# A change to a kernel

A Trainium2 kernel in raw Bass. Each change is traced through the code before it is run; then its result is given, and at the end why.

## The inputs

From the reference program:

~~~python
kernel_name = 'mk_gnn_resnorm_d2_gnn_r8_f4b518'
~~~

The reference program's inputs, by name, type and shape:

~~~text
x: float32 [6250, 160]
src: int32 [100000]
dst: int32 [100000]
edge_attr_10: float32 [100000, 10]
edge_attr_32: float32 [100000, 32]
edge_attr_4: float32 [100000, 4]
node_vec1: float32 [6250, 1]
L0_gnn_W1: float32 [64, 8, 64]
L0_gnn_W2: float32 [32, 8, 64]
L0_gnn_W3: float32 [64, 8, 32]
L0_gnn_W4: float32 [32, 8, 32]
L0_gnn_Wm: float32 [160, 160]
L0_gnn_bm: float32 [160]
L0_gnn_Wu: float32 [320, 160]
L0_gnn_bu: float32 [160]
L1_gnn_W_si0: float32 [64, 64]
L1_gnn_W_si1: float32 [32, 32]
L1_gnn_W_l1_0: float32 [64, 64]
L1_gnn_W_l1_1: float32 [32, 32]
L1_gnn_W_l2_00: float32 [64, 64]
L1_gnn_W_l2_10: float32 [32, 64]
L1_gnn_W_l2_01: float32 [64, 32]
L1_gnn_W_l2_11: float32 [32, 32]
L1_gnn_W_fc1: float32 [10, 100]
L1_gnn_W_fc2: float32 [100, 192]
~~~

## The kernel

This version passes the check below. Parts that the changes do not touch are left out, as marked.

~~~python
import math
from contextlib import ExitStack
import concourse.bass as bass
from concourse import mybir
F32 = mybir.dt.float32
I32 = mybir.dt.int32
BF16 = mybir.dt.bfloat16
ALU = mybir.AluOpType
ACT = mybir.ActivationFunctionType
AX = mybir.AxisListType
P = 128
NODES, EDGES = 6250, 100000
BLOCKS = 50
NODE_ROWS = BLOCKS * P
TILES = 784
PAD_NODE = NODES
CHUNK = 16
CHUNKS = TILES // CHUNK
BATCH = 4
BATCHES = TILES // BATCH
ENTRY = 6
FIELD = 8
PAIRS = TILES // 2
WINDOW = 4
SPAN = 40
FAST_BLOCKS = -(-NODES // P)
TPB = 4
BLOCK_EDGES = TPB * P
EDGE_BLOCKS = TILES // TPB
# ... lines 30 to 46 left out
S, V, D = 64, 32, 160
ROWS = 18
SLOTS = ROWS * P
LEAST = 14 * P
NB = 32
GW = NB * D
MW = D + 1
RW = D + 2
# ... lines 55 to 57 left out
K1 = 1.0 / math.sqrt(S * 8) / math.sqrt(2.0)
K2 = 1.0 / (math.sqrt(3.0) * math.sqrt(V * 8)) / math.sqrt(2.0)
K3 = 1.0 / math.sqrt(S * 8) / math.sqrt(2.0)
K4 = 1.0 / math.sqrt(V * 8) / math.sqrt(2.0)
class Chain:
    def __init__(self, eng, sem, base=0):
        self.eng, self.sem, self.base, self.n = eng, sem, base, 0
    def step(self, ins):
        self.n += 1
        return ins.then_inc(self.sem, 1)
    def settle(self):
        self.eng.wait_ge(self.sem, self.base + self.n)
    def link(self, ins):
        self.step(ins)
        self.settle()
def unrolled(eng, tiles, unroll, *stages, at_body=None):
    most = max(lead for lead, _ in stages)
    for step in range(-most, 0):
# ... lines 76 to 78 left out
    for step in range(tiles):
# ... lines 80 to 84 left out
def skewed(eng, tiles, unroll, *stages):
    most = max(lead for lead, _ in stages)
    loops = (tiles - max(most, 1)) // unroll
    for step in range(-most, 0):
# ... lines 89 to 95 left out
    for step in range(loops * unroll, tiles):
# ... lines 97 to 113 left out
def build_program(nc, t, out):
    ctx = ExitStack()
    with ctx:
# ... lines 117 to 120 left out
        def sem(name, where=ctx):
            return where.enter_context(nc.semaphore(name))
# ... lines 123 to 125 left out
        v.sb, v.ps, v.sem = sb, ps, sem
        v.products = dram("products", (FAST_BLOCKS * P, GW))
        v.sums0 = [dram(f"sums0_{r}", (TABLE_ROWS, MW)) for r in range(COPIES)]
        v.placed = dram("placed", (FAST_BLOCKS * SLOTS + TILES * P, RW))
# ... lines 130 to 132 left out
        v.length_parts = nc.dram_tensor("length_parts", (30, TILES * P + TAIL), BF16).ap()
        v.ring_places = nc.dram_tensor("ring_places", (1, BATCHES * ENTRY), I32).ap()
        v.near_rows = nc.dram_tensor("near_rows", (1, TILES * P), BF16).ap()
# ... lines 136 to 143 left out
        v.w_tail = sb("w_tail", [97, D])
        v.w_nodes = sb("w_nodes", [P, 320])
# ... lines 146 to 150 left out
        v.w_post = sb("w_post", [P, 480])
        v.slot = sb("slot", [P, BLOCKS * CHUNK], I32)
        v.local = sb("local", [P, TILES])
        v.bucket = sb("bucket", [P, BLOCKS * CHUNK])
        v.before = sb("before", [P, P])
        v.earlier = sb("earlier", [P, CHUNK, CHUNK])
        v.held = [sb(f"held{k}", [P, FAST_BLOCKS]) for k in range(2)]
        v.src_col = sb("src_col", [P, TILES])
        v.dst_col = sb("dst_col", [P, TILES])
        v.src_int = sb("src_int", [P, TILES], I32)
        v.dst_int = sb("dst_int", [P, TILES], I32)
        v.quarter_node = sb("quarter_node", [P, WINDOW])
# ... lines 163 to 179 left out
def front_phase(nc, t, v):
    with ExitStack() as local:
        sb = lambda name, shape, dt=F32: v.sb(name, shape, dt, local)
# ... lines 183 to 188 stand in the diff
        TILE_RING = 16
        SLOT_SETS = 4
        SET = 8
        SPREADS = 3
        IDS_LEAD = 6
        UNIT = NB // 2
        UNITS = 2 * FAST_BLOCKS
        RING = 5
        RING_QUADS = RING * UNIT
        WRAP = WINDOW - 1
        PARTS6 = 6
        ring = sb("quad_ring", [P, RING_QUADS + WRAP, D])
        work = sb("front_work", [P, 64 * P])
        features = [work[:, 4 * P * h:4 * P * h + 4 * P].rearrange("p (a b) -> p a b", b=P) for h in range(4)]
        spread = [work[:, 16 * P * (1 + g):16 * P * (2 + g)].rearrange("p (j e) -> p j e", j=WINDOW) for g in range(SPREADS)]
        opening = work[:, 16 * P:64 * P]
        grid = opening[0:CHUNKS, 0:16 * P].bitcast(I32).rearrange("c (j e) -> c j e", j=CHUNK)
        falls = opening[0:CHUNKS, 16 * P:32 * P]
        near = opening[0:CHUNKS, 32 * P:40 * P].bitcast(BF16).rearrange("c (j e) -> c j e", j=CHUNK)
        tile_first = v.src_col[:].bitcast(I32)
        bucket_int = work[:, 0:TILES].bitcast(I32)
        local_int = work[:, 8 * P:8 * P + TILES].bitcast(I32)
# ... lines 211 to 213 left out
        wa, wb = sb("w_first", [P, 512]), sb("w_second", [P, 256])
        alone = [[sb(f"x_alone{k}{m}", [P, P]) for m in range(4)] for k in range(2)]
        g = [sb(f"g{k}", [P, NB, D]) for k in range(2)]
# ... lines 217 to 220 left out
        zeros = sb("zeros", [P, TAIL_ROWS * RW // P])
        fc1_all = sb("fc1_all", [96, 100])
# ... lines 223 to 236 left out
        least, most, base, over, quad = (small[:, n, :] for n in range(5))
        lowest, highest = sb("lowest", [CHUNKS, CHUNK]), sb("highest", [CHUNKS, CHUNK])
        turns = sb("turns", [CHUNKS, 1, 20])
        laps = sb("laps", [CHUNKS, CHUNK, 20])
        ints = sb("ints", [CHUNKS, 3, CHUNK], I32)
        chunk = sb("chunk", [CHUNKS, 1])
        quarter = sb("quarter", [P, 1], I32)
# ... lines 244 to 250 stand in the diff
        v.counted = counted = sem("r_counted")
        ranks_full, held_ready, rank_chain, tie_chain = sem("ranks_full"), sem("held_ready"), sem("r_rank_chain"), sem("r_tie_chain")
        loaded, scaled, fc1_split, merged, cleared = sem("loaded"), sem("scaled"), sem("fc1_split"), sem("merged"), sem("cleared")
        grid_in, firsts_in, iotas, chain_sem = sem("grid_in"), sem("firsts_in"), sem("iotas"), sem("w_chain")
# ... lines 255 to 257 left out
        v.quads_in = quads_in = [sem(f"quads_in{n}") for n in range(RING)]
# ... lines 259 to 263 left out
        v.edges_in = edges_in = [sem(f"edges_in{k}") for k in range(4)]
        v.scattered = scattered = [sem(f"scattered{k}") for k in range(TILE_RING)]
        v.ones_set = ones_set = sem("ones_set")
# ... lines 267 to 277 stand in the diff
                pool.memset(v.ones[:], 1.0).then_inc(filled, 1)
                pool.memset(v.ones2[:], 1.0)
                pool.iota(v.count_row[:], [[1, P]], base=0, channel_multiplier=0, allow_small_or_imprecise_dtypes=True)
                pool.iota(course[:], [[MEAN_NODES, EDGE_BLOCKS]], base=0, channel_multiplier=0, allow_small_or_imprecise_dtypes=True)
                for lap in range(lap_of(EDGE_BLOCKS - 1) + 1):
                    in_lap = [b for b in range(EDGE_BLOCKS) if lap_of(b) == lap]
                    pool.memset(origin[:, in_lap[0]:in_lap[-1] + 1], float(lap * LAP_NODES))
                pool.iota(lowest[:], [[UNIT, 2], [0, 8]], base=-UNIT, channel_multiplier=2 * UNIT, allow_small_or_imprecise_dtypes=True)
                pool.iota(turns[:].rearrange("c a b -> c (a b)"), [[RING_QUADS, 20]], base=RING_QUADS, channel_multiplier=0, allow_small_or_imprecise_dtypes=True)
                pool.iota(v.dump_before[:], [[0, P]], base=DUMP, channel_multiplier=1,
                          allow_small_or_imprecise_dtypes=True).then_inc(filled, 1)
                pool.memset(v.before[:], 1.0).then_inc(filled, 1)
                pool.memset(v.earlier[:], 1.0).then_inc(filled, 1)
                pool.wait_ge(filled, 5)
                pool.affine_select(out=v.ident[:], in_=v.ident[:], compare_op=ALU.not_equal, fill=1.0,
                                   base=0, pattern=[[-1, P]], channel_multiplier=1).then_inc(filled, 1)
                pool.affine_select(out=v.dump_before[:], in_=v.dump_before[:], compare_op=ALU.is_gt, fill=0.0,
                                   base=0, pattern=[[-1, P]], channel_multiplier=1).then_inc(filled, 1)
                pool.affine_select(out=v.before[:], in_=v.before[:], compare_op=ALU.is_gt, fill=0.0,
                                   base=0, pattern=[[1, P]], channel_multiplier=-1).then_inc(filled, 1)
                pool.affine_select(out=v.earlier[:], in_=v.earlier[:], compare_op=ALU.is_gt, fill=0.0,
                                   base=0, pattern=[[1, CHUNK], [-1, CHUNK]], channel_multiplier=0).then_inc(filled, 1)
                pool.iota(quarter[:], [[0, 1]], base=0, channel_multiplier=1)
# ... lines 301 to 333 stand in the diff
                      (v.w_out0[:], t["w_out0"]), (v.w_out1[:], t["w_out1"]), (v.fc1[:], t["fc1"]), (v.fc2[:], t["fc2"]),
                      (v.dst_int[:], t["dst_cols"]), (v.a_col[:], t["a_cols"]),
                      (v.w_nodes[0:S, 0:128], t["w_node0"]), (v.w_nodes[64:96, 128:192], t["w_node1"]),
                      (v.w_nodes[96:128, 192:256], t["w_node1"]), (v.w_nodes[96:128, 256:320], t["w_node1"]),
                      (v.w_post[0:S, 0:64], t["w_out0"][0:S, :]), (v.w_post[64:96, 64:96], t["w_out1"][S:96, :]),
                      (v.w_post[96:128, 96:128], t["w_out1"][S:96, :]), (v.w_post[0:S, 192:224], t["w_out1"][0:S, :]),
                      (v.w_post[64:96, 128:192], t["w_out0"][S:96, :]), (v.w_post[0:S, 320:352], t["w_out1"][0:S, :]),
                      (v.w_post[96:128, 224:288], t["w_out0"][S:96, :]), (v.w_post[0:S, 352:384], t["w_out1"][0:S, :]),
                      (v.w_post[96:128, 384:416], t["w_out1"][S:96, :]), (v.w_post[96:128, 416:480], t["w_out0"][S:96, :])]
        late_loads += [(fc1_all[32 * j + 10 * i:32 * j + 10 * i + 10, :], t["fc1"]) for j in range(3) for i in range(3)]
        STARTS_AT = 6
        assert len(late_loads) <= CHUNKS - 8
        with nc.Block() as block:
            @block.sync
            def _(sp):
                def load_x(b):
                    if b >= 2:
                        sp.wait_ge(units_full, (b - 2) * PARTS6 + PARTS6)
                    at = slice(b * P, b * P + P)
                    one, two, three, four = alone[b % 2]
                    sp.dma_start(one[0:64, :], t["x_t"][0:64, at]).then_inc(x_in[b % 2], 16)
                    sp.dma_start(two[64:96, :], t["x_t"][64:96, at]).then_inc(x_in[b % 2], 16)
                    sp.dma_start(three[96:128, :], t["x_t"][96:128, at]).then_inc(x_in[b % 2], 16)
                    sp.dma_start(four[64:96, :], t["x_t"][128:160, at]).then_inc(x_in[b % 2], 16)
# ... lines 358 to 362 left out
                    sp.dma_start(id_rows[h][:], v.near_rows[:, edges]).then_inc(edges_in[h], 16)
                    sp.dma_start(features[h][0:32, :, :].rearrange("p a b -> p (a b)"), t["e32_t"][:, edges]).then_inc(edges_in[h], 16)
# ... lines 365 to 377 stand in the diff
                        if batch < BATCHES:
                            load_batch(batch)
                        if h == 2 and c + 4 < FAST_BLOCKS:
                            load_x(c + 4)
# ... lines 382 to 386 left out
                for k in range(TILE_RING):
                    sp.wait_ge(scattered[k], 16 * (TILES // TILE_RING))
            @block.gpsimd
            def _(pool):
                def scatter(i, k):
# ... lines 392 to 395 left out
                        pool.wait_ge(slots_taken, tile // SET + 1)
                    if tile % 2 == 0:
# ... lines 398 to 409 stand in the diff
                words = {}
                OF_RING = "a place is a quad between 0 and UNITS * UNIT less the ring's laps before it, a column 0 or D"
# ... lines 412 to 417 left out
                def unit(b, j):
                    if b >= FAST_BLOCKS:
# ... lines 420 to 425 stand in the diff
                        pe.wait_ge(units_taken, n - 1)
                    if j < 4:
                        last = pe.matmul(into[:], xs[j][:], wa[:], start=True, stop=True)
                    else:
                        m = 2 * (j - 4)
                        pe.matmul(into[:, 0:256], xs[m][:], wb[:], start=True, stop=True)
                        last = pe.matmul(into[:, 256:512], xs[m + 1][:], wb[:], start=True, stop=True)
                    last.then_inc(units_full, 1)
                def rank(b):
                    if b >= FAST_BLOCKS:
                        return
                    pe.wait_ge(counted, b + 1)
                    if b:
                        pe.wait_ge(held_ready, b)
                        pe.wait_ge(rank_chain, b * 7)
                    pe.matmul(p_rank[:, 0:FAST_BLOCKS], v.before[:], count[:], start=True, stop=False)
                    pe.matmul(p_rank[:, 0:FAST_BLOCKS], v.ones[:], v.held[b % 2][:], start=False, stop=True).then_inc(ranks_full, 1)
# ... lines 443 to 451 left out
                def expand(i, k):
                    pair = i * (CHUNK // 2) + k
                    batch, bank_now = pair // 2, p_pair[pair % len(p_pair)]
                    if pair == 0:
# ... lines 456 to 464 stand in the diff
                        load_words(batch + 1)
                    pe.wait_ge(built, batch + 1)
                    if pair >= len(p_pair):
                        pe.wait_ge(copied, pair - len(p_pair) + 1)
                    for n in range(2):
                        q = pair % 2 * 2 + n
                        slot = nc.s_assert_within(words[batch][q] & (2 ** FIELD - 1), 0, RING_QUADS - 1, skip_runtime_bounds_check_because=OF_RING)
                        for j in range(WINDOW - 1):
                            pe.matmul(bank_now[:, n * D:n * D + D], spread[batch % SPREADS][:, j, q * P:q * P + P],
                                      ring[:, bass.ds(slot + j, 1), :].rearrange("p a b -> p (a b)"), start=(n == 0 and j == 0), stop=False)
                    m = pair % 2
                    slot = nc.s_assert_within(words[batch][2 * m] >> FIELD, 0, RING_QUADS + WRAP - 1, skip_runtime_bounds_check_because=OF_RING)
                    column = nc.s_assert_within(words[batch][2 * m + 1] >> FIELD, 0, D, skip_runtime_bounds_check_because=OF_RING)
                    pe.matmul(bank_now[:, bass.ds(column, D)], spread[batch % SPREADS][:, WINDOW - 1, m * P:m * P + P],
                              ring[:, bass.ds(slot, 1), :].rearrange("p a b -> p (a b)"), start=False, stop=True).then_inc(expanded, 1)
                def produce(i, k):
# ... lines 481 to 491 stand in the diff
                pe.wait_ge(units_taken, FAST_BLOCKS * PARTS6)
                violations = bank[0]
# ... lines 494 to 496 left out
                for m, (m0, m1) in enumerate(((0, P), (P, MW))):
# ... lines 498 to 508 left out
            def _(act):
                def take_unit(b, j):
                    if b >= FAST_BLOCKS:
# ... lines 512 to 517 stand in the diff
                    eight = full[:].rearrange("p (h b c) -> p h b c", h=2, c=V)
                    if j < 4:
                        last = act.copy(into[:, 8 * j:8 * j + 8, 0:S], full[:].rearrange("p (b c) -> p b c", c=S))
                    elif j == 4:
                        for c in range(3):
                            act.copy(into[:, 8 + 8 * c:16 + 8 * c, S + 32 * c:S + 32 * c + 32], eight[:, 0, :, :])
                        last = act.copy(into[:, 0:8, S:S + 32], eight[:, 1, :, :])
                    else:
                        act.copy(into[:, 0:8, S + 32:S + 64], eight[:, 0, :, :])
                        last = act.copy(into[:, 0:8, S + 64:S + 96], eight[:, 1, :, :])
                    last.then_inc(units_taken, 1)
# ... lines 529 to 543 stand in the diff
                    h = batch % 4
                    act.wait_ge(edges_in[h], batch // 4 * 32 + 32)
                    for n in range(1, 4):
                        last = act.copy(features[h][32 * n:32 * n + 32, :, :], features[h][0:32, :, :])
                    last.then_inc(features_spread, 1)
                def copy_pair(i, k):
# ... lines 550 to 553 left out
                            act.wait_ge(scattered[at + n], 16 * (tile // TILE_RING))
                        act.copy(message[:, at:at + BATCH, MW:RW], v.local[:, tile:tile + BATCH].unsqueeze(2))
                    act.wait_ge(expanded, pair + 1)
# ... lines 557 to 588 stand in the diff
                    tables.link(dve.tensor_tensor(laps[:], quad.unsqueeze(2).broadcast_to([CHUNKS, CHUNK, 20]), turns[:].broadcast_to([CHUNKS, CHUNK, 20]), ALU.is_ge))
                    tables.link(dve.tensor_reduce(over, laps[:], AX.X, ALU.add))
                    tables.link(dve.scalar_tensor_tensor(ints[:, 2, :], over, float(-RING_QUADS), quad, ALU.mult, ALU.add))
                    tables.link(dve.tensor_tensor(over, most, base, ALU.subtract))
                    tables.link(dve.tensor_scalar(long[:], over, float(4 * WINDOW - 5), None, ALU.is_gt))
# ... lines 594 to 600 left out
                    tables.link(dve.tensor_tensor(fourth[:, 0, :], fourth[:, 0, :], of_pair[:, :, 0], ALU.add))
                    tables.link(dve.tensor_scalar(fourth[:, 0, :], fourth[:, 0, :], float(WINDOW - 1), None, ALU.add))
                    tables.step(dve.scalar_tensor_tensor(in_entry(0), of_batch(0), float(2 ** FIELD), of_tile(0), ALU.mult, ALU.add))
                    tables.link(dve.tensor_copy(fourth[:, 1, :], second))
                    tables.step(dve.scalar_tensor_tensor(in_entry(1), of_batch(1), float(D * 2 ** FIELD), of_tile(1), ALU.mult, ALU.add))
                    tables.settle()
                    dve.tensor_scalar(entry[:, :, BATCH:ENTRY], of_batch(1), float(P), None, ALU.mult).then_inc(tables_ready, 1)
                def nears():
                    dve.tensor_tensor(near, grid, ints[:, 1, :].unsqueeze(2).broadcast_to([CHUNKS, CHUNK, P]), ALU.subtract).then_inc(near_ready, 1)
                    tables.link(dve.tensor_scalar(quarter[:], quarter[:], 5, None, ALU.logical_shift_right))
                    tables.link(dve.tensor_copy(quarter_f[:], quarter[:]))
                    for j in range(WINDOW):
                        tables.step(dve.tensor_scalar(v.quarter_node[:, j:j + 1], quarter_f[:], float(4 * j), None, ALU.add))
                def steps_down():
                    nodes = grid.rearrange("c j e -> c (j e)")
                    tables.step(dve.tensor_tensor(falls[:, 0:CHUNK * P - 1], nodes[:, 0:CHUNK * P - 1], nodes[:, 1:], ALU.is_gt))
                    tables.link(dve.tensor_tensor(fall[:, 0:1], nodes[:, CHUNK * P - 1:], next_first[:], ALU.is_gt))
                    tables.link(dve.tensor_reduce(fall[:, 1:2], falls[:, 0:CHUNK * P - 1], AX.X, ALU.max))
                    tables.link(dve.tensor_tensor(fall[:, 2:3], fall[:, 0:1], fall[:, 1:2], ALU.add))
                def misfits():
                    tables.step(dve.tensor_scalar(small[:, 7, :], base, 0.25, None, ALU.mult))
                    tables.link(dve.tensor_tensor(over, most, base, ALU.subtract))
                    tables.link(dve.tensor_tensor(small[:, 5, :], small[:, 7, :], quad, ALU.subtract))
                    tables.link(dve.tensor_tensor(small[:, 5, :], small[:, 5, :], small[:, 5, :], ALU.mult))
                    tables.link(dve.tensor_scalar(small[:, 6, :], over, float(4 * WINDOW - 1), 0.0, ALU.subtract, ALU.max))
                    tables.link(dve.tensor_tensor(small[:, 7, :], small[:, 5, :], small[:, 6, :], ALU.add))
                    of_pair = long[:].rearrange("c (p q) -> c p q", q=2)
                    tables.link(dve.tensor_tensor(fourth[:, 2, :], of_pair[:, :, 0], of_pair[:, :, 1], ALU.mult))
                    tables.link(dve.tensor_reduce(fourth[:, 3, 0:1], fourth[:, 2, :], AX.X, ALU.add))
                    tables.link(dve.tensor_reduce(chunk[:, 0:1], small[:, 7, :], AX.X, ALU.add))
                    tables.link(dve.tensor_tensor(chunk[:, 0:1], chunk[:, 0:1], fourth[:, 3, 0:1], ALU.add))
                def block_bases():
                    dve.wait_ge(firsts_in, 16)
                    tables.step(dve.tensor_copy(v.block_base[:, 1:], tile_first.rearrange("p (b j) -> p b j", j=TPB)[:, 1:, 0]))
# ... lines 635 to 637 left out
                    tables.step(dve.tensor_scalar(steps[:, EDGE_BLOCKS - 1:], v.block_base[:, EDGE_BLOCKS - 1:], -1.0, float(NODES - 1), ALU.mult, ALU.add))
                    tables.link(dve.tensor_tensor(course[:], course[:], v.block_base[:], ALU.subtract))
                    tables.step(dve.tensor_scalar(beyond[:, 0, :], steps[:], float(SUB - 1), None, ALU.is_gt, ALU.add, accum_out=excess[:, 0:1]))
                    tables.link(dve.tensor_tensor(course[:], course[:], course[:], ALU.mult))
                    dve.tensor_scalar(beyond[:, 1, :], course[:], float(DRIFT * DRIFT), None, ALU.is_gt, ALU.add, accum_out=excess[:, 1:2]).then_inc(excess_ready, 1)
                def weights():
                    dve.wait_ge(loaded, 16 * len(late_loads))
                    dve.tensor_copy(v.src_col[:], v.src_int[:])
                    dve.tensor_copy(v.dst_col[:], v.dst_int[:])
                    for weight, k in ((v.w_nodes[0:S, 0:128], 1.0 / math.sqrt(S)), (v.w_nodes[S:P, 128:320], 1.0 / math.sqrt(V)),
                                      (v.w_out0, 0.125 / math.sqrt(96.0)), (v.w_out1, 0.125 / math.sqrt(96.0)),
                                      (v.fc1, math.sqrt(2.0 / 10.0)), (v.fc2, 0.1),
                                      (fc1_all, math.sqrt(2.0 / 10.0)), (v.w_post, 0.125 / math.sqrt(96.0))):
                        whole = weight[:, :]
# ... lines 652 to 654 left out
                def weight_parts():
                    dve.tensor_copy(fc1_part[0][:], fc1_all[:]).then_inc(fc1_split, 1)
                    for n in range(1, 3):
                        dve.wait_ge(fc1_split, 2 * n - 1)
                        dve.tensor_tensor(fc1_all[:], fc1_all[:], fc1_part[n - 1][:], ALU.subtract).then_inc(fc1_split, 1)
                        dve.wait_ge(fc1_split, 2 * n)
                        dve.tensor_copy(fc1_part[n][:], fc1_all[:]).then_inc(fc1_split, 1)
# ... lines 662 to 664 left out
                def tally(b):
                    if b >= FAST_BLOCKS:
                        return
                    own = v.bucket[:, b * CHUNK:b * CHUNK + CHUNK]
                    if b:
                        dve.wait_ge(rank_chain, b * 5)
                    chain = Chain(dve, tie_chain, b * 7)
                    chain.step(dve.tensor_tensor(hot[:], own.unsqueeze(1).broadcast_to([P, FAST_BLOCKS, CHUNK]),
                                                 v.count_row[:, 0:FAST_BLOCKS].unsqueeze(2).broadcast_to([P, FAST_BLOCKS, CHUNK]), ALU.is_equal))
                    chain.link(dve.tensor_tensor(ties[:], own.unsqueeze(2).broadcast_to([P, CHUNK, CHUNK]),
                                                 own.unsqueeze(1).broadcast_to([P, CHUNK, CHUNK]), ALU.is_equal))
                    dve.tensor_reduce(count[:], hot[:], AX.X, ALU.add).then_inc(counted, 1)
                    chain.link(dve.tensor_tensor(ties[:], ties[:], v.earlier[:], ALU.mult))
                    for w in (8, 4, 2):
                        chain.link(dve.tensor_tensor(ties[:, :, 0:w], ties[:, :, 0:w], ties[:, :, w:2 * w], ALU.add))
                    chain.step(dve.tensor_tensor(tied[:], ties[:, :, 0:1].rearrange("p a b -> p (a b)"), ties[:, :, 1:2].rearrange("p a b -> p (a b)"), ALU.add))
                    assert chain.n == 7
                def settle_places(b):
                    if not 0 <= b < FAST_BLOCKS:
                        return
                    k = b % 2
                    chain = Chain(dve, rank_chain, b * 7)
                    dve.wait_ge(ranks_full, b + 1)
                    dve.wait_ge(tie_chain, b * 7 + 7)
                    dve.wait_ge(counted, b + 1)
                    dve.tensor_tensor(v.held[1 - k][:], v.held[k][:], count[:], ALU.add).then_inc(held_ready, 1)
                    if b == TAILS_CLEAR:
                        dve.tensor_copy(held_early[:], v.held[k][:])
                    chain.link(dve.tensor_tensor(picked[:], hot[:].rearrange("p a t -> p t a"),
                                                 p_rank[:, 0:FAST_BLOCKS].unsqueeze(1).broadcast_to([P, CHUNK, FAST_BLOCKS]), ALU.mult))
                    chain.link(dve.tensor_reduce(ahead[:], picked[:], AX.X, ALU.add))
                    chain.link(dve.tensor_tensor(place[:], ahead[:], tied[:], ALU.add))
                    at = slice(b * CHUNK, b * CHUNK + CHUNK)
                    chain.step(dve.tensor_scalar(full[:], place[:], float(SLOTS), 1.0e6, ALU.is_ge, ALU.mult))
                    chain.link(dve.scalar_tensor_tensor(ahead[:], v.bucket[:, at], float(SLOTS), place[:], ALU.mult, ALU.add))
                    chain.link(dve.tensor_tensor(ahead[:], ahead[:], full[:], ALU.max))
                    chain.step(dve.scalar_tensor_tensor(v.slot[:, at], spare_row[:], float(b * CHUNK * P), ahead[:], ALU.add, ALU.min))
                    assert chain.n == 7
                def build(i, h):
# ... lines 704 to 718 left out
                    for j in range(WINDOW - 1):
                        dve.scalar_tensor_tensor(spread[batch % SPREADS][:, j, :], p_node[h % 2][:], v.quarter_node[:, j:j + 1], flat, ALU.is_equal, ALU.mult)
                    for m in range(2):
                        edges = bass.ds(longer[m] + 2 * P * m, P)
                        last = dve.scalar_tensor_tensor(spread[batch % SPREADS][:, WINDOW - 1, m * P:m * P + P], p_node[h % 2][:, edges],
                                                        v.quarter_node[:, WINDOW - 1:WINDOW], flat[:, edges], ALU.is_equal, ALU.mult)
                    last.then_inc(built, 1)
# ... lines 726 to 745 stand in the diff
                unrolled(dve, BATCHES, 4, (0, build), (0, between))
                sums = Chain(dve, chain_sem, tables.n)
                dve.wait_ge(held_summed, 1)
                sums.step(dve.tensor_scalar(misfit[:, 0:1], bank[0][0:FAST_BLOCKS, 16:17], float(SLOTS), 0.0, ALU.subtract, ALU.max))
                sums.link(dve.tensor_scalar(misfit[:, 1:2], bank[0][0:FAST_BLOCKS, 16:17], -1.0, float(LEAST), ALU.mult, ALU.add))
                sums.link(dve.tensor_scalar(misfit[:, 2:3], misfit[:, 1:2], 0.0, None, ALU.max))
                sums.link(dve.tensor_scalar(misfit[:, 4:5], bank[0][0:FAST_BLOCKS, 17:18], float(LEAST), 0.0, ALU.subtract, ALU.max))
                sums.link(dve.tensor_tensor(misfit[:, 5:6], misfit[:, 0:1], misfit[:, 2:3], ALU.add))
                dve.tensor_tensor(misfit[:, 3:4], misfit[:, 5:6], misfit[:, 4:5], ALU.add).then_inc(misfit_ready, 1)
                dve.wait_ge(merged, 1)
                dve.tensor_copy(v.wmu_a[:], bank[1][:, 0:D])
                dve.tensor_copy(v.w_tail[0:33, :], bank[2][0:33, 0:D])
# ... lines 758 to 761 left out
def normalise(dve, act_wait, chain, raw, stats, outs, signal, passed):
# ... lines 763 to 770 left out
    chain.settle()
def layer0(nc, t, v):
    with ExitStack() as local:
# ... lines 774 to 777 left out
        rows = [big[:, NB * k:NB * k + NB, :] for k in range(2)]
        placed_rows = [flat[:, ROWS * RW * k:ROWS * RW * (k + 1)].rearrange("p (j d) -> p j d", d=RW) for k in range(N)]
        tables = [flat[:, COPIES * MW * k:COPIES * MW * (k + 1)].rearrange("p (r d) -> p r d", d=MW) for k in range(N)]
        work = v.sb("work", [P, 64 * P], F32, local)
        hot = [work[:, ROWS * P * k:ROWS * P * (k + 1)].rearrange("p (j n) -> p j n", n=P) for k in range(2)]
        same = work[:, 0:4 * P].rearrange("p (a b) -> p a b", b=P)
# ... lines 784 to 788 left out
        PIECE = 10 * (TILES * P + TAIL) // P // PIECES
        apart = work[:, 2 * ROWS * P:2 * ROWS * P + 5 * PIECE]
        piece = [apart[:, PIECE * k:PIECE * k + PIECE] for k in range(2)]
        part = [[apart[:, 2 * PIECE + PIECE // 2 * (3 * k + n):2 * PIECE + PIECE // 2 * (3 * k + n + 1)].bitcast(BF16) for n in range(3)] for k in range(2)]
        e = v.sb("e", [P, U, NB], F32, local)
# ... lines 794 to 814 left out
        zeroed, cleared, quads_before = v.quads_in[3], v.quads_in[4], 16 * 19
# ... lines 816 to 847 left out
        with nc.Block() as block:
# ... lines 849 to 877 left out
            def slow_sync(sp):
# ... lines 879 to 882 left out
                with sp.Fori(0, TILES // U) as i:
                    for k in range(U):
# ... lines 885 to 887 left out
                        sp.dma_start(targets[:, k, :], t["src_rows"][bass.ds(tile, 1), :].broadcast_to([P, P])).then_inc(edges_in[k], 16)
                sp.wait_ge(scatter_done, done_before + U + TILES)
# ... lines 890 to 894 left out
            def slow_gpsimd(pool):
                pool.wait_ge(cleared, quads_before + 16 * 3 * COPIES)
                pool.sem_inc(scatter_done, U)
                def gather(i, k):
# ... lines 899 to 902 left out
                    pool.indirect_dma_start(rows[k % 2].rearrange("p b d -> p (b d)"), None, v.products[:, :],
                                            bass.IndirectOffsetOnAxis(source_idx[k][:, 0:1], 0)).then_inc(rows_in[k], 16)
                def scatter(i, k):
# ... lines 906 to 908 left out
                    pool.indirect_dma_start(v.sums0[k][:, :], bass.IndirectOffsetOnAxis(target_idx[k][:, 0:1], 0),
                                            total[:, k, :], None, compute_op=ALU.add).then_inc(scattered[k], 16)
                    pool.wait_ge(scattered[k], i * 16 + placed_before + 16)
                    pool.sem_inc(scatter_done, 1)
                with pool.Fori(0, TILES // U) as i:
# ... lines 914 to 937 left out
            def nodes_vector(dve, fast):
# ... lines 939 to 952 left out
                def select(i, k):
# ... lines 954 to 956 left out
                    for g in range(3):
                        part = slice(6 * g, 6 * g + 6)
                        last = dve.tensor_tensor(hot[k % 2][:, part, :], v.count_row[:].unsqueeze(1).broadcast_to([P, 6, P]),
                                                 placed_rows[k][:, part, RW - 1:RW].broadcast_to([P, 6, P]), ALU.is_equal)
                    last.then_inc(chosen, 1)
                def measure(i, k):
# ... lines 963 to 965 left out
                    chain.link(dve.scalar_tensor_tensor(raw[k][:], x[k][:], 2.0, p_h[k % 2], ALU.mult, ALU.add))
# ... lines 967 to 970 left out
                def norm(i, k):
# ... lines 972 to 979 left out
                    chain.settle()
                    dve.sem_inc(xn_ready, 1)
                def finish(i, k):
# ... lines 983 to 991 left out
                    dve.scalar_tensor_tensor(own[:, 0:S], out[:, S:128], a, xn_parts[k][:, 0:S], ALU.mult, ALU.add)
                    dve.scalar_tensor_tensor(own[:, S:D].rearrange("p (c i) -> p i c", i=3), parts[:, :, V:64], a,
                                             xn_parts[k][:, S:D].rearrange("p (i c) -> p i c", i=3), ALU.mult, ALU.add).then_inc(outs_ready, 1)
# ... lines 995 to 1003 left out
            def slow_vector(dve):
# ... lines 1005 to 1008 left out
                with dve.Fori(0, TILES // U) as i:
                    for k in range(U):
# ... lines 1011 to 1017 left out
                        chain.link(dve.tensor_reduce(dup[:, k:k + 1], scratch[:, k, :], AX.X, ALU.max))
                        chain.step(dve.tensor_tensor(target_idx[k][:], dup[:, k:k + 1], v.src_col[:, bass.ds(tile, 1)], ALU.max))
                        dve.wait_ge(rows_in[k], i * 16 + placed_before + 16)
                        chain.link(dve.tensor_tensor(rows[k % 2], rows[k % 2],
                                                     e[:, k, :].unsqueeze(2).broadcast_to([P, NB, D]), ALU.mult))
                        assert chain.n == STEPS
                        dve.tensor_reduce(msg[:, k, 0:D], rows[k % 2].rearrange("p b c -> p c b"), AX.X, ALU.add).then_inc(messages, 1)
# ... lines 1025 to 1028 left out
            def nodes_tensor(pe, fast):
# ... lines 1030 to 1056 left out
                def update(i, k):
                    pe.wait_ge(sums_turned, i * N + k + 3)
                    pe.matmul(p_h[k % 2], at_a[k][:], v.wmu_a[:], start=False, stop=False)
                    pe.matmul(p_h[k % 2], tail[k][:], v.w_tail[:], start=False, stop=True).then_inc(h_full, 1)
# ... lines 1061 to 1067 left out
                def outputs(i, k):
# ... lines 1069 to 1071 left out
                    pe.matmul(p_out[k % 2][:, 0:256], xn_t[k][:, 0, :], v.w_nodes[:, 0:256], start=True, stop=True)
                    pe.matmul(p_out[k % 2][:, 256:320], xn_t[k][:, 1, :], v.w_nodes[:, 256:320], start=True, stop=True).then_inc(outs_full, 1)
# ... lines 1074 to 1079 left out
            def slow_tensor(pe):
# ... lines 1081 to 1086 left out
                pe.wait_ge(totals, totals_before + TILES)
# ... lines 1088 to 1146 left out
def layer1_edges(nc, t, v, out):
    with ExitStack() as local:
# ... lines 1149 to 1153 left out
        same = v.sb("e_same", [P, U, P], F32, local)
# ... lines 1155 to 1248 left out
        with nc.Block() as block:
# ... lines 1250 to 1284 left out
            def slow_sync(sp):
# ... lines 1286 to 1290 left out
                with sp.Fori(0, TILES // U) as i:
                    for k in range(U):
# ... lines 1293 to 1296 left out
                        sp.dma_start(targets[:, k, :], t["dst_rows"][bass.ds(tile, 1), :].broadcast_to([P, P])).then_inc(edges_in[k], 16)
# ... lines 1298 to 1314 left out
            def slow_gpsimd(pool):
# ... lines 1316 to 1323 left out
                def scatter(i, k):
                    pool.wait_ge(totals, i * U + k + 1)
                    pool.sem_inc(passed, 1)
                    pool.indirect_dma_start(v.sums1[k][:, :], bass.IndirectOffsetOnAxis(target_idx[k][:, 0:1], 0),
                                            total[:, k, :], None, compute_op=ALU.add).then_inc(scattered[k], 16)
# ... lines 1329 to 1335 left out
            def fast_vector(dve):
# ... lines 1337 to 1359 left out
                def carry(b):
# ... lines 1361 to 1366 left out
                    dve.tensor_tensor(first, first, lap_sums[lap_of(b) % 2][:, :, bass.ds(column, 1)], ALU.add).then_inc(carried, 1)
# ... lines 1368 to 1417 left out
            def slow_vector(dve):
# ... lines 1419 to 1421 left out
                def prepare(i, k):
# ... lines 1423 to 1428 left out
                    dve.tensor_copy(source_idx[k][:], v.src_int[:, bass.ds(tile, 1)]).then_inc(idx_ready, 1)
# ... lines 1430 to 1432 left out
                def weigh(i, k):
# ... lines 1434 to 1440 left out
                    dve.tensor_tensor(prod[:, k, :, :], w[:, 0:128].rearrange("p (g c) -> p g c", g=2),
                                      y[:, k, 0:S].unsqueeze(1).broadcast_to([P, 2, S]), ALU.mult).then_inc(prods, 1)
# ... lines 1443 to 1453 left out
            def fast_tensor(pe):
# ... lines 1455 to 1504 left out
                def combine(g):
# ... lines 1506 to 1515 left out
                    pe.matmul(p_res[0:GROUP, 0:S], part(5), v.w_post[:, 416:480], start=False, stop=True).then_inc(combined, 1)
# ... lines 1517 to 1712 left out
def kernel(**inputs):
# ... lines 1714 to 1729 left out
    w1, w2, w3, w4 = (a[f"L0_gnn_W{n}"] for n in (1, 2, 3, 4))
# ... lines 1731 to 1759 left out
~~~

## The check

Each version is built for the chip and then run in the instruction-level simulator with its race detector on. The run must end, and the outputs must be finite and agree with the reference within bounds. A version can fail by a data race, a semaphore race, a deadlock, NaN or inf, wrong values, a read of memory that it has not written, or a refusal by the build. The simulator fills memory that was never written with NaN and refuses most reads of bytes that still belong to an earlier tile.

## Change 1, to the kernel above

~~~diff
--- before.py
+++ after.py
@@ -183,6 +183,7 @@
         sem = lambda name: v.sem(name, local)
         TAIL_ROWS = SLOTS - LEAST
         LEAD = 3
+        RANK_LEAD = 2
         CLEARED_AT_ONCE = 2
         CLEAR_PIECES = -(-FAST_BLOCKS // CLEARED_AT_ONCE)
         TAILS_CLEAR = CLEAR_PIECES + 4
@@ -244,7 +245,8 @@
         quarter_f = sb("quarter_f", [P, 1])
         bank = [v.ps(f"g_bank{k}", [P, 512], local) for k in range(8)]
         p_pair, p_node, p_unit, p_rank = bank[0:3], bank[3:5], bank[5:7], bank[7]
-        first_loads, filled, apart = sem("first_loads"), sem("filled"), sem("apart")
+        weights_in, sources_in, filled, apart = sem("weights_in"), sem("sources_in"), sem("filled"), sem("apart")
+        weights_scaled, g_cleared, late_cleared = sem("weights_scaled"), sem("g_cleared"), sem("late_cleared")
         x_in = [sem(f"x_in{k}") for k in range(2)]
         g_out = [sem(f"g_out{k}") for k in range(2)]
         units_full, units_taken = sem("units_full"), sem("units_taken")
@@ -267,11 +269,9 @@
         with nc.Block() as block:
             @block.sync
             def _(sp):
-                sp.dma_start(v.src_int[:], t["src_cols"]).then_inc(first_loads, 16)
                 sp.dma_start(grid, t["dst_rows"].rearrange("(c j) e -> c j e", j=CHUNK)).then_inc(grid_in, 16)
                 sp.dma_start(next_first[:], t["dst_flat"][CHUNK * P:CHUNK * P * (CHUNKS + 1), :].rearrange("(c e) a -> c (e a)", c=CHUNKS)[:, 0:1],
                              allow_slow_non_contiguous=True).then_inc(grid_in, 16)
-                sp.dma_start(tile_first, t["dst_cols"][0:1, :].broadcast_to([P, TILES])).then_inc(firsts_in, 16)
             @block.gpsimd
             def _(pool):
                 pool.memset(v.ident[:], 0.0).then_inc(filled, 1)
@@ -301,33 +301,18 @@
                 pool.iota(spare_row[:], [[P, CHUNK]], base=FAST_BLOCKS * SLOTS, channel_multiplier=1, allow_small_or_imprecise_dtypes=True)
             @block.scalar
             def _(act):
-                act.dma_start(wa[0:S, :], t["w1"]).then_inc(first_loads, 16)
-                act.dma_start(wb[0:S, :], t["w3"]).then_inc(first_loads, 16)
+                act.dma_start(wa[0:S, :], t["w1"]).then_inc(weights_in, 16)
+                act.dma_start(wb[0:S, :], t["w3"]).then_inc(weights_in, 16)
                 for i in range(2):
-                    act.dma_start(wa[64 + 32 * i:96 + 32 * i, :], t["w2"]).then_inc(first_loads, 16)
-                    act.dma_start(wb[64 + 32 * i:96 + 32 * i, :], t["w4"]).then_inc(first_loads, 16)
+                    act.dma_start(wa[64 + 32 * i:96 + 32 * i, :], t["w2"]).then_inc(weights_in, 16)
+                    act.dma_start(wb[64 + 32 * i:96 + 32 * i, :], t["w4"]).then_inc(weights_in, 16)
             @block.vector
             def _(dve):
                 for k in range(2):
                     for m in range(4):
                         dve.memset(alone[k][m][:], 0.0)
-                dve.memset(zeros[:], 0.0)
-                for k in range(2):
-                    dve.memset(g[k][:, 8:NB, S:D], 0.0)
-                dve.memset(fc1_all[:], 0.0)
-                dve.memset(v.w_post[:], 0.0)
-                dve.memset(v.w_nodes[:], 0.0)
-                dve.memset(v.w_tail[32:64, :], 0.0)
                 dve.memset(v.bucket[:, TILES:], 64.0)
                 dve.memset(v.held[0][:], 0.0)
-                dve.wait_ge(first_loads, 16 * 7)
-                dve.tensor_scalar(bucket_int, v.src_int[:], 7, None, ALU.logical_shift_right).then_inc(apart, 1)
-                dve.tensor_scalar(local_int, v.src_int[:], P - 1, None, ALU.bitwise_and).then_inc(apart, 1)
-                for weight, k in ((wa[0:S, :], K1), (wa[S:P, :], K2), (wb[0:S, :], K3), (wb[S:P, :], K4)):
-                    dve.tensor_scalar(weight, weight, k, None, ALU.mult)
-                dve.wait_ge(apart, 2)
-                dve.tensor_copy(v.bucket[:, 0:TILES], bucket_int)
-                dve.tensor_copy(v.local[:], local_int)
         late_loads = [(v.wm_t[:, 0, :], t["wm_t"][0:P, :]), (v.wm_t[0:32, 1, :], t["wm_t"][P:D, :]),
                       (v.wu_bot[:, 0, :], t["wu_bot"][0:P, :]), (v.wu_bot[0:32, 1, :], t["wu_bot"][P:D, :]),
                       (v.wu_main[:], t["wu_top"][0:P, :]), (v.w_tail[64:96, :], t["wu_top"][P:D, :]), (v.w_tail[96:97, :], t["bu"]),
@@ -365,13 +350,17 @@
                 def clear(b0, b1):
                     sp.dma_start(v.placed[0:FAST_BLOCKS * SLOTS, :].rearrange("(a s) d -> a s d", s=SLOTS)[b0:b1, LEAST:, :].rearrange("a (p r) d -> p a (r d)", p=P),
                                  zeros[:].unsqueeze(1).broadcast_to([P, b1 - b0, TAIL_ROWS * RW // P])).then_inc(cleared, 16)
-                for b in range(2):
-                    load_x(b)
+                load_x(0)
+                sp.dma_start(v.src_int[:], t["src_cols"]).then_inc(sources_in, 16)
+                load_x(1)
+                sp.dma_start(tile_first, t["dst_cols"][0:1, :].broadcast_to([P, TILES])).then_inc(firsts_in, 16)
                 load_x(2)
+                sp.wait_ge(apart, 4)
                 sp.wait_ge(tables_out, 32)
                 for batch in range(4):
                     load_batch(batch)
                 load_x(3)
+                sp.wait_ge(late_cleared, 5)
                 for c in range(CHUNKS):
                     for h in range(4):
                         batch = 4 * (c + 1) + h
@@ -398,12 +387,20 @@
                         pool.wait_ge(copied, tile // 2 + 1)
                     pool.indirect_dma_start(v.placed[:, :], bass.IndirectOffsetOnAxis(slots_now[tile // SET % SLOT_SETS][:, tile % SET:tile % SET + 1], 0),
                                             message[:, tile % TILE_RING, :], None).then_inc(scattered[tile % TILE_RING], 16)
+                for k in range(2):
+                    if k:
+                        pool.wait_ge(g_cleared, k)
+                    pool.memset(g[k][:, 8:NB, S:D], 0.0).then_inc(g_cleared, 1)
                 pool.wait_ge(tables_ready, 1)
                 pool.dma_start(v.ring_places.rearrange("a (c j) -> (a c) j", c=CHUNKS), entry[:].rearrange("c h j -> c (h j)")).then_inc(tables_out, 16)
                 pool.wait_ge(near_ready, 1)
                 pool.dma_start(v.near_rows.rearrange("a (c e) -> (a c) e", c=CHUNKS), near.rearrange("c j e -> c (j e)")).then_inc(tables_out, 16)
                 pool.wait_ge(tables_out, 32)
                 pool.dma_start(v.places[:], v.ring_places).then_inc(tables_out, 16)
+                for n, cleared_now in enumerate((zeros[:], fc1_all[:], v.w_post[:], v.w_nodes[:], v.w_tail[32:64, :])):
+                    if n:
+                        pool.wait_ge(late_cleared, n)
+                    pool.memset(cleared_now, 0.0).then_inc(late_cleared, 1)
                 unrolled(pool, TILES, CHUNK, (0, scatter))
             @block.tensor
             def _(pe):
@@ -420,6 +417,8 @@
                         return
                     n = b * PARTS6 + j
                     xs, into = alone[b % 2], p_unit[n % 2]
+                    if n == 0:
+                        pe.wait_ge(weights_scaled, 4)
                     if j == 0:
                         pe.wait_ge(x_in[b % 2], b // 2 * 64 + 64)
                     if n >= 2:
@@ -456,9 +455,13 @@
                         pe.wait_ge(tables_out, 48)
                         load_words(0)
                         for u in range(2):
-                            pe.wait_ge(quads_in[u], 32 if u == 0 else 16)
-                    if k % 4 == 0:
+                            pe.wait_ge(quads_in[u], 16)
+                    if pair == 4:
+                        pe.wait_ge(quads_in[2], 16)
+                    if k % 4 == 0 and pair:
                         u = i * 2 + k // 4 + 2
+                        if u == RING - 1:
+                            pe.wait_ge(quads_in[0], 32)
                         if u < UNITS:
                             pe.wait_ge(quads_in[u % RING], (u // RING + 1) * (32 if u % RING == 0 else 16))
                     if pair % 2 == 1:
@@ -481,11 +484,12 @@
                     if k < PARTS6:
                         unit(i + LEAD, k)
                     elif k == PARTS6:
-                        rank(i + LEAD)
+                        rank(i + RANK_LEAD)
                 for b in range(LEAD):
                     for j in range(PARTS6):
                         unit(b, j)
-                    rank(b)
+                    if b:
+                        rank(b - 1)
                 unrolled(pe, PAIRS, CHUNK // 2, (IDS_LEAD, spread_ids), (2, expand), (2, produce))
                 pe.wait_ge(held_ready, FAST_BLOCKS)
                 pe.wait_ge(copied, PAIRS)
@@ -512,6 +516,8 @@
                         return
                     n = b * PARTS6 + j
                     into, full = g[b % 2], p_unit[n % 2]
+                    if j == 0:
+                        act.wait_ge(g_cleared, b % 2 + 1)
                     if j == 0 and b >= 2:
                         act.wait_ge(g_out[b % 2], b // 2 * 16)
                     act.wait_ge(units_full, n + 1)
@@ -529,15 +535,20 @@
                     if j == PARTS6 - 1:
                         act.wait_ge(units_taken, n + 1)
                         act.dma_start(v.products[b * P:b * P + P, :], into[:].rearrange("p b d -> p (b d)")).then_inc(g_out[b % 2], 16)
+                def load_wrap(u):
+                    quads = v.products.rearrange("(g n) (b c) -> (n b) g c", n=4, b=NB)
+                    act.dma_start(ring[:, RING_QUADS:, :], quads[:, u * UNIT:u * UNIT + WRAP, :]).then_inc(quads_in[0], 16)
                 def load_unit(u):
                     if u >= UNITS:
                         return
                     b, at = u // 2, u % RING * UNIT
+                    if u == RING:
+                        act.wait_ge(quads_in[0], 32)
                     act.wait_ge(g_out[b % 2], b // 2 * 16 + 16)
                     quads = v.products.rearrange("(g n) (b c) -> (n b) g c", n=4, b=NB)
                     act.dma_start(ring[:, at:at + UNIT, :], quads[:, u * UNIT:u * UNIT + UNIT, :]).then_inc(quads_in[u % RING], 16)
-                    if u % RING == 0:
-                        act.dma_start(ring[:, RING_QUADS:, :], quads[:, u * UNIT:u * UNIT + WRAP, :]).then_inc(quads_in[0], 16)
+                    if u % RING == 0 and u:
+                        load_wrap(u)
                 def spread_features(batch):
                     if batch >= BATCHES:
                         return
@@ -557,32 +568,56 @@
                     act.copy(message[:, at:at + 2, 0:D], p_pair[pair % len(p_pair)][:, 0:2 * D].rearrange("p (n d) -> p n d", n=2)).then_inc(copied, 1)
                     if pair % 2 == 1:
                         spread_features(pair // 2 + 4)
+                    if pair == 1:
+                        load_unit(3)
                     if k % 4 == 3:
                         load_unit(i * 2 + k // 4 + 4)
+                    if pair == 3:
+                        load_wrap(0)
                 def take(i, k):
                     if k < PARTS6:
                         take_unit(i + LEAD, k)
-                for b in range(LEAD):
-                    for j in range(PARTS6):
-                        take_unit(b, j)
-                    if b:
-                        load_unit(2 * b - 2)
-                        load_unit(2 * b - 1)
-                for batch in range(4):
+                for j in range(PARTS6):
+                    take_unit(0, j)
+                for j in range(PARTS6):
+                    take_unit(1, j)
+                    if j == 2:
+                        load_unit(0)
+                spread_features(0)
+                load_unit(1)
+                for j in range(PARTS6):
+                    take_unit(2, j)
+                for batch in range(1, 3):
                     spread_features(batch)
+                load_unit(2)
+                spread_features(3)
                 act.wait_ge(ones_set, 1)
                 unrolled(act, PAIRS, CHUNK // 2, (0, copy_pair), (0, take))
             @block.vector
             def _(dve):
                 tables = Chain(dve, chain_sem)
+                def scale_weights():
+                    dve.wait_ge(weights_in, 16 * 6)
+                    for weight, k in ((wa[0:S, :], K1), (wa[S:P, :], K2), (wb[0:S, :], K3), (wb[S:P, :], K4)):
+                        dve.tensor_scalar(weight, weight, k, None, ALU.mult).then_inc(weights_scaled, 1)
+                def buckets():
+                    dve.wait_ge(sources_in, 16)
+                    dve.tensor_scalar(bucket_int, v.src_int[:], 7, None, ALU.logical_shift_right).then_inc(apart, 1)
+                    dve.tensor_scalar(local_int, v.src_int[:], P - 1, None, ALU.bitwise_and).then_inc(apart, 1)
+                    dve.wait_ge(apart, 2)
+                    dve.tensor_copy(v.bucket[:, 0:TILES], bucket_int).then_inc(apart, 1)
+                    dve.tensor_copy(v.local[:], local_int).then_inc(apart, 1)
                 def positions():
                     dve.wait_ge(grid_in, 32)
                     tables.step(dve.tensor_reduce(least, grid, AX.X, ALU.min))
-                    tables.link(dve.tensor_reduce(most, grid, AX.X, ALU.max))
+                    tables.step(dve.tensor_reduce(most, grid, AX.X, ALU.max))
+                    scale_weights()
+                    tables.settle()
                     tables.link(dve.tensor_copy(ints[:, 0, :], least))
                     tables.link(dve.tensor_scalar(ints[:, 1, :], ints[:, 0, :], -4, None, ALU.bitwise_and))
                     tables.link(dve.tensor_copy(base, ints[:, 1, :]))
-                    tables.step(dve.tensor_scalar(highest[:], lowest[:], float(4 * UNIT - WINDOW), float(UNITS * UNIT - WINDOW), ALU.add, ALU.min))
+                    tables.link(dve.tensor_scalar(highest[:], lowest[:], float(4 * UNIT - WINDOW), float(UNITS * UNIT - WINDOW), ALU.add, ALU.min))
+                    tables.step(dve.memset(highest[0:1, 0:8], float(2 * UNIT - WINDOW)))
                     tables.link(dve.tensor_scalar(small[:, 5, :], base, 0.25, None, ALU.mult))
                     tables.link(dve.tensor_tensor(small[:, 6, :], small[:, 5, :], lowest[:], ALU.max))
                     tables.link(dve.tensor_tensor(quad, small[:, 6, :], highest[:], ALU.min))
@@ -726,20 +761,20 @@
                 side = {STARTS_AT: block_bases, STARTS_AT + 1: misfits, len(late_loads) + 3: weights, len(late_loads) + 5: weight_parts}
                 def between(i, h):
                     if h == 0:
-                        settle_places(i + LEAD - 1)
+                        settle_places(i + RANK_LEAD - 1)
                     if h == 1:
-                        tally(i + LEAD)
+                        tally(i + RANK_LEAD)
                     if h == 3 and i in side:
                         side[i]()
                 dve.memset(message[:, :, D:MW], 1.0).then_inc(ones_set, 1)
                 positions()
                 nears()
+                buckets()
+                dve.wait_ge(apart, 4)
                 tally(0)
                 steps_down()
                 settle_places(0)
                 tally(1)
-                settle_places(1)
-                tally(2)
                 tables.settle()
                 dve.wait_ge(tables_out, 32)
                 dve.wait_ge(tables_out, 48)
~~~

### Trace

1. The diff, hunk by hunk.
 - `RANK_LEAD = 2` is new; `LEAD` stays 3.
 - `first_loads` splits into `weights_in` and `sources_in`; `weights_scaled`, `g_cleared`, `late_cleared` are new.
 - The loads of `src_int` and `tile_first` move from the first block to the second block's sync queue.
 - Five late memsets and the clear of `g` move from vector to gpsimd; scaling and the bucket split move into the second block.
 - Sync gains waits on `apart` 4 and `late_cleared` 5.
 - Tensor gains `weights_scaled` and different `quads_in` waits; `rank` moves one block later.
 - Scalar gets `load_wrap`, a reordered prologue, and a `g_cleared` wait.
 - Vector gets a memset on `highest[0:1, 0:8]` and shifted `settle_places`/`tally`.

2. Weights. Six DMAs add 96 to `weights_in`, and `scale_weights` waits `16 * 6`. Four in-place scalings write disjoint pieces of `wa` and `wb`, each adding 1. The first matmul has `if n == 0: pe.wait_ge(weights_scaled, 4)`, and later ones follow in the same queue. `settle()` after the scaling still covers `least` and `most`. This place is ordered.

3. Clearing `g`. Gpsimd writes `g[0]`, then `g[1]` after `g_cleared` 1. For b=0 scalar waits 1, for b=1 it waits 2, before any copy into that buffer. These memsets precede gpsimd's waits on vector, so they depend on nothing.

4. Late clears. Gpsimd runs five chained memsets after issuing the `places` DMA. `zeros` feeds `clear`, and `fc1_all`, `w_post`, `w_nodes`, `w_tail` receive late loads. Are the users held? Sync executes `sp.wait_ge(late_cleared, 5)` before `for c in range(CHUNKS)`, where the loop's remaining loads and clears sit. `weights()` then waits `loaded`, so vector is behind the memsets too. Row 32 of `w_tail` is rewritten by vector only after that.

5. `bucket_int` occupies work columns 0..783 and `local_int` 1024..1807, both inside `features[0..3]` (columns 0..2047). Could `load_batch` overwrite them early? Sync waits `apart` 4, which is complete only after both copies to `v.bucket` and `v.local`. `grid` begins at column 2048 and is not touched. `tally(0)` follows a vector wait on 4.

6. Scalar copies `v.local` into `message` before its `expanded` wait; formerly a block end covered that. Now `spread_features(0)` waits `edges_in[0]` at 32, and those DMAs were issued by sync after `apart` 4. Scalar is therefore ordered after the write of `v.local`. `ones_set` still covers the column of ones, `D:MW`.

7. Startup cycle? Sync issues x 0, sources, x 1, firsts, then `load_x(2)` waits `units_full` 6. Tensor needs only x 0, the weights and scalar's takes for that. Vector's `positions`, `nears` and `buckets` need only DMAs, so `tables_out` reaches 32 without tensor. Scalar takes units 0 and 1 before `spread_features(0)`. Tensor's `rank(0)` comes after units of b=1 and needs `counted` 1; `settle_places(0)` then gets `ranks_full` 1. `rank(1)` needs `counted` 2, `held_ready` 1 and `rank_chain` 7, all supplied before vector's loop. No cycle appears.

8. Steady rank order. In chunk 0 vector does build 0, `settle_places(1)`, build 1, `tally(2)`. Tensor issues `rank(2)` at k=6, after expanding pair 6, which already needs `built` 4. So `counted` 3 is met. In chunk 1 `settle_places(2)` waits `ranks_full` 3, and build 4 needs only expansion of batch 1. At the tail i=46 has `tally(48)` and `rank(48)`; i=47 has `settle_places(48)`, giving `held_ready` 49. `count` is rewritten by `tally(b+1)` only after `settle_places(b)` saw `ranks_full` b+1.

9. Ring units. `highest` for the first eight tiles becomes 28, so slots reach 31: units 0 and 1, the two awaited at pair 0. Pair 4 waits units 2 and 3; tiles 8..15 reach 60+3=63, inside those. Pair 8 waits `quads_in[0]` 32 and unit 4; tiles 16..23 reach 76+3=79, below the wrap rows. Pair 12 waits `quads_in[0]` 64. About 1024 sorted edges cover roughly 64 nodes, or 16 quads, so 28 should not bind; `misfits` would flag it otherwise.

10. Can increments of `quads_in[0]` mix? `load_unit(0)` gives 16. `load_wrap(0)` is issued after copying pair 3, which follows tensor's wait at pair 0. `load_unit(5)` at pair 7 first waits 32, so its increments start only then. Tensor's wait for 32 at pair 8 can be met only by the first two DMAs. The warning in the Trainium skill's DMA page about two DMAs in flight on one semaphore is respected, since 64 is a full count. The rewrite of wrap rows is ordered by that 32 as well.

11. `g_out`: `load_unit(0)` and `load_unit(1)` wait 16 before b=2 is stored; `load_unit(3)` at pair 1 waits `g_out[1]` 16, before b=3 is stored at k=5; `load_unit(4)` waits 32. Product reads all follow their writes.

12. `v.slot` is the tightest place. The last step of `settle_places(0)` is not settled there, and on `rank_chain` `tally(1)` waits only for 5; its `tie_chain` waits, though, are for vector compute issued after that step. Formerly `settle_places(1)` in the prologue waited past 7. Who copies block 0's slots into `slots_now`, and with which wait, lies in left-out lines (possibly 704 to 718). The Trainium skill's VectorE page says AWS's compiler treats a same-engine read-after-write as needing a semaphore, so the copy has to come behind a wait that covers the slot write, its own or one in `tally(1)`. The printed lines do not show that the wait is missing, so no fault is established.

13. `highest`: the computing instruction became a `link`, so the memset follows it; the next `link` waits both before use. Partition 0 start and fp32 are legal for vector.

14. Every printed access closes. The riskiest new access is scalar's early read of `v.local`, closed by `sp.wait_ge(apart, 4)` through `edges_in[0]`; the residual doubt is the unseen slot copy after the shorter rank lead. The forecast is a pass.

Verdict before the run: it passes the check (chance of passing: 71 in 100).

### Result

The version passed the check. It also gave the right result on a Trainium2 chip.

## Why change 1 passed

A near version failed with a data race:

~~~text
RaceCondition: Single-core race (core 0)
WRITE(quad_ring) without proper synchronization with prior op WRITE(quad_ring) that updates quads_in0 to 32, but this WRITE only waited on quads_in0 >= 16. Both are SDMA packets (numbered per (queue, engine) ring, over the whole run, in the order their producers registered them): prior is packets on HWDGE queue of Activation (qActDynamicHW) engines 0,1,2,3,4,5,6,7,8,9,10,11,12,13,14,15 (#14 on engine 0); current is packets on HWDGE queue of Activation (qActDynamicHW) engines 0,1,2,3,4,5,6,7,8,9,10,11,12,13,14,15 (#17 on engine 0): same ring (engine 0), but no packet from #14 up to (not includi [cut]
[cut]
~~~

From that version to this one:

~~~diff
--- before.py
+++ after.py
@@ -461,5 +461,5 @@
                     if k % 4 == 0 and pair:
                         u = i * 2 + k // 4 + 2
-                        if u == RING:
+                        if u == RING - 1:
                             pe.wait_ge(quads_in[0], 32)
                         if u < UNITS:
@@ -543,4 +543,6 @@
                         return
                     b, at = u // 2, u % RING * UNIT
+                    if u == RING:
+                        act.wait_ge(quads_in[0], 32)
                     act.wait_ge(g_out[b % 2], b // 2 * 16 + 16)
                     quads = v.products.rearrange("(g n) (b c) -> (n b) g c", n=4, b=NB)
~~~

The easiest place to break was the second write of the wrap rows. `load_wrap(0)` now runs after pair 3 and fills `ring[:, RING_QUADS:, :]`, raising `quads_in[0]` from 16 to 32. At pair 7 `load_unit(5)` runs, and because `u % RING == 0 and u` holds it calls `load_wrap(5)`, which writes the same three rows.

Both transfers are on the Activation queue. The Trainium skill's DMA page says the same queue does not order two DMAs, and only the full completion count shows that the data landed. `if u == RING: act.wait_ge(quads_in[0], 32)` supplies that wait before either transfer of unit 5 is issued.

The near version lacks this wait. The diff's other hunk moves tensor's wait for 32 from pair 12 to pair 8; both places come after pair 7's `expanded`, so that hunk does not order `load_wrap(5)`. The message names two writes of `quad_ring`: the prior one updates `quads_in0` to 32, while the current one had waited only for 16. The prior is `load_wrap(0)`; the current is `load_wrap(5)`, the next write of those rows, since only `load_wrap` writes them. The 16 likely reached scalar through tensor's `pe.wait_ge(quads_in[u], 16)` at pair 0 and `expanded`.

The rule comes from the skill page, and the message applies it.

The trace in hindsight. Step 10 decided it: it found the 32 from `load_wrap(0)`, the wait before `load_unit(5)` at pair 7, and the wrap rows ordered by it. Step 9's waits recount correctly: 32 at pair 8, 64 at pair 12. Steps checked; Step 14 ranks the early read of `v.local` as riskiest; the near run shows that the wrap rewrite was the place that actually broke. Step 12's doubt about `slots_now`, and the loop contents in step 4, rested on left-out lines; the pass shows that the checker found no such race, without printing the waits.

To carry over. When a change delays a ring's first wrap write, check that the next DMA to those rows is issued behind a wait for the earlier one's full semaphore count, on the issuing engine or on another engine whose later increment it has waited for; sharing its queue is not enough.
